# A change to a kernel

A Trainium2 kernel in Tile for eight cores. Each change is traced through the code before it is run; then its result is given, and at the end why.

## The inputs

From the reference program:

~~~python
kernel_name = 'mk_cond_resid_d2_seqx_r2_08221c'
~~~

The reference program's inputs, by name, type and shape, before any split over the cores:

~~~text
x: bfloat16 [4, 1024, 1024]
cond_2048: bfloat16 [4, 1024]
L0_cond_W_emb: bfloat16 [1024, 2048]
L0_cond_b_emb: bfloat16 [2048]
L0_cond_g_norm: bfloat16 [1024]
L0_cond_W_qkv: bfloat16 [1024, 3072]
L0_cond_g_q: bfloat16 [64]
L0_cond_g_k: bfloat16 [64]
L0_cond_W_out: bfloat16 [1024, 1024]
L1_cond_b: bfloat16 [1024]
~~~

## The kernel

This version passes the check below.

~~~python
import concourse.bass as bass
import concourse.tile as tile
from concourse import mybir
from concourse.libnrt import PhysicalAddress, get_dma_mask_from_physical, logical_to_physical_core_id
from concourse.masks import make_identity
BF = mybir.dt.bfloat16
F32 = mybir.dt.float32
A = mybir.AluOpType
AF = mybir.ActivationFunctionType
POOL = mybir.EngineType.Pool
SP = mybir.EngineType.SP
ALL = ("core_a", "core_b", "hbm")
PAIR = ("core_a", "core_b")
def input_shard_spec():
    return {
        "x": (PAIR, None, None),
        "L0_cond_W_emb": (None, ALL),
        "L0_cond_W_out": (None, "hbm"),
        "L1_cond_b": ("hbm",),
    }
def _target(arm, r):
    base = arm.logical - arm.logical % 8
    phys = logical_to_physical_core_id(base + r, arm.node_id_4)
    pa = PhysicalAddress.from_phys(phys, node_id=arm.node_id_4)
    return pa, get_dma_mask_from_physical(arm.pa.phys, phys)
def kernel(tc, ins, outs):
    nc = tc.nc
    x, cond = ins["x"], ins["cond_2048"]
    We, be = ins["L0_cond_W_emb"], ins["L0_cond_b_emb"]
    gn, Wqkv = ins["L0_cond_g_norm"], ins["L0_cond_W_qkv"]
    gq, gk = ins["L0_cond_g_q"], ins["L0_cond_g_k"]
    Wo, b1 = ins["L0_cond_W_out"], ins["L1_cond_b"]
    out = outs[0]
    pieces = [(0, 2), (256, 2), (512, 2), (768, 1), (896, 1)]
    gath0 = nc.dram_tensor("gath0", [128, 7, 2, 512], BF, kind="Internal")
    qb = [(0, 256), (256, 256), (512, 256), (768, 128), (896, 128)]
    sq_blk = [(0, 512), (512, 256), (768, 128), (896, 128)]
    trips = [(0, 0, 4), (1, 0, 4), (2, 0, 4), (3, 0, 4), (4, 0, 3), (4, 3, 4)]
    pid = nc.partition_id()
    half = pid & 1
    ENG = mybir.EngineType
    with (
        tc.sbuf_pool(name="sb", bufs=1) as sb,
        tc.sbuf_pool(name="wk", bufs=2) as wk,
        tc.sbuf_pool(name="pt", bufs=3) as pt,
        tc.psum_pool(name="psS", bufs=2) as psS,
        tc.psum_pool(name="psA", bufs=4) as psA,
        tc.manual_schedule(engines={ENG.PE, ENG.Activation, ENG.DVE, ENG.Pool, ENG.SP}),
    ):
        ident = sb.tile([128, 128], BF, name="ident")
        rows = [sb.tile([128, 128], BF, name=f"rows{i}") for i in range(2)]
        We_s = wk.tile([128, 8, 256], BF, name="We_s", tag="We", bufs=1)
        xt = [sb.tile([128, 1024], BF, name=f"xt{i}") for i in range(8)]
        Wall = wk.tile([128, 6, 8, 256], BF, name="Wall", tag="W", bufs=1)
        W_s = [[Wall[:, 2 * i + j] for j in range(2)] for i in range(2)]
        Wv = Wall[:, 4:6].rearrange("p a k c -> p (a k c)").rearrange("p (k c) -> p k c", k=8)
        Wo_s = [sb.tile([128, 4, 512], BF, name=f"Wo{i}") for i in range(2)]
        b1_s = sb.tile([128, 512], BF, name="b1_s")
        oT = [sb.tile([128, 4, n], BF, name=f"oT{i}") for i, (_, n) in enumerate(qb)]
        peer = [sb.tile([128, p1 - p0, qb[b][1]], BF, name=f"peer{i}") for i, (b, p0, p1) in enumerate(trips)]
        ssr = sb.tile([128, 8, 2], F32, name="ssr")
        ost = [None, None] + [sb.tile([128, n, 512], BF, name=f"ost{i + 2}") for i, (_, n) in enumerate(pieces[2:])]
        for t in rows:
            nc.vector.memset(t[:], 0.0)
        nc.scalar.dma_start(out=rows[0][0:32, :], in_=cond[:, :].rearrange("b (k c) -> (b k) c", c=128))
        nc.scalar.preload_act_table_set("natural_log_exp_and_others")
        nc.sync.dma_start(out=We_s[:], in_=We[:, :].rearrange("(k p) c -> p k c", p=128))
        nc.scalar.dma_start(out=rows[1][0:16, :], in_=be[:].rearrange("(r c) -> r c", c=128))
        nc.scalar.dma_start(out=rows[1][16:24, :], in_=gn[:].rearrange("(r c) -> r c", c=128))
        for w, g in enumerate((gq, gk)):
            nc.scalar.dma_start(
                out=rows[1][24 + w : 25 + w, :].rearrange("a (d c) -> a d c", d=2),
                in_=g[:].rearrange("(a d c) -> a d c", a=1, d=1).broadcast_to([1, 2, 64]),
            )
        xr = x[0, :, :].rearrange("(n p) d -> p n d", p=128)
        Wr = Wqkv[:, :].rearrange("(k p) c -> p k c", p=128)
        for i in range(4):
            nc.sync.dma_start(out=xt[i][:], in_=xr[:, i, :])
        for w in (1, 0):
            nc.sync.dma_start(out=W_s[w][0][:], in_=Wr[:, :, bass.ds(half * 512 + 1024 * w, 256)])
        for i in range(4, 8):
            nc.sync.dma_start(out=xt[i][:], in_=xr[:, i, :])
        nc.sync.dma_start(out=Wv[:], in_=Wr[:, :, bass.ds(half * 512 + 2048, 512)])
        for w in range(2):
            nc.sync.dma_start(out=W_s[w][1][:], in_=Wr[:, :, bass.ds(half * 512 + 1024 * w + 256, 256)])
        nc.sync.dma_start(
            out=Wo_s[0][:], in_=Wo[bass.ds(half * 512, 512), :].rearrange("(k p) c -> p k c", p=128)
        )
        nc.sync.dma_start(
            out=Wo_s[1][:], in_=Wo[bass.ds(512 - half * 512, 512), :].rearrange("(k p) c -> p k c", p=128)
        )
        nc.sync.dma_start(out=b1_s[:], in_=b1[:].rearrange("(a c) -> a c", a=1).broadcast_to([128, 512]))
        make_identity(nc, ident[:])
        e6 = sb.tile([128, 1], F32, name="e6")
        nc.vector.memset(e6[:], 1e-6)
        with tc.collective(
            replica_groups=[list(range(8))],
            shared_outs=[ssr[:]],
            sems=1,
        ) as cc:
            cps = psA.tile([128, 128], BF, name="cps", tag="acc")
            nc.tensor.transpose(cps[:], rows[0][:], ident[:])
            condT = sb.tile([128, 8, 4], BF, name="condT")
            nc.vector.tensor_copy(condT[:], cps[:, 0:32].rearrange("p (b k) -> p k b", b=4))
            eps = psA.tile([128, 2, 4], F32, name="eps", tag="acc")
            for c in range(2):
                for k in range(8):
                    nc.tensor.matmul(
                        eps[:, c, :],
                        We_s[:, k, 128 * c : 128 * c + 128],
                        condT[:, k, :],
                        start=(k == 0),
                        stop=(k == 7),
                    )
            ssm = sb.tile([128, 2, 4, 2], F32, name="ssm")
            nc.vector.tensor_copy(ssm[:], eps[:].unsqueeze(3).broadcast_to([128, 2, 4, 2]))
            inc = cc.remote_dma_broadcast_einops(
                ssr[:],
                ssm[:].rearrange("p c b d -> p c (b d)"),
                remote_sem=cc.sems[0],
                rearrange="R p c S -> S p R c",
            )
            cc.wait_inc(cc.sems[0], inc, acquire=[ssr[:]])
            vps = psA.tile([128, 128], BF, name="vps", tag="acc")
            nc.tensor.transpose(vps[:], rows[1][:], ident[:])
            vec = sb.tile([128, 26], F32, name="vec")
            ssx = sb.tile([128, 8], F32, name="ssx")
            rx = sb.tile([128, 8], F32, name="rx")
            xnT = wk.tile([128, 8, 1024], BF, name="xnT", tag="xnT", bufs=1)
            dg = {}
            KO = (4, 5, 6, 7, 0, 1, 2, 3)
            def x_stats(i):
                scr = wk.tile([128, 1024], BF, name="scr", tag=f"scr{i % 2}", bufs=1)
                if i % 2 == 0:
                    nc.scalar.activation(scr[:], xt[i][:], AF.Square, accum_out=ssx[:, i : i + 1])
                else:
                    nc.vector.scalar_tensor_tensor(
                        scr[:], xt[i][:], 1.0, xt[i][:], A.mult, A.mult, accum_out=ssx[:, i : i + 1]
                    )
            def x_rms(i, n=1):
                sl = slice(i, i + n)
                nc.scalar.activation(rx[:, sl], ssx[:, sl], AF.Ln, scale=1.0 / 1024, bias=e6[:])
                nc.scalar.activation(rx[:, sl], rx[:, sl], AF.Exp, scale=-0.5)
                for j in range(i, i + n):
                    dg[j] = wk.tile([128, 128], BF, name=f"dg{j}", tag="dg", bufs=4)
                    r1 = rx[:, j : j + 1]
                    if j == 1:
                        nc.scalar.activation(dg[j][:], ident[:], AF.Identity, scale=r1)
                    else:
                        nc.vector.tensor_scalar(dg[j][:], ident[:], r1, None, A.mult)
            def x_tr(ps, i, db):
                c = 128 * (i % 4)
                nc.tensor.matmul(
                    ps[:, c : c + 128], xt[i][:, 128 * db : 128 * db + 128], dg[i][:], start=True, stop=True
                )
            def x_mod(ps, th, db):
                dst = xnT[:, db, 512 * th : 512 * th + 512]
                if db in (0, 1, 4, 6):
                    nc.vector.tensor_scalar(
                        dst, ps, s1[:, db : db + 1], ssb[:, 8 + db : 9 + db], A.mult, A.add
                    )
                else:
                    nc.scalar.activation(
                        dst, ps, AF.Identity, scale=s1[:, db : db + 1], bias=ssb[:, 8 + db : 9 + db]
                    )
            def x_banks(n):
                big = [psS.tile([128, 2, 512], F32, name="psxx", tag="S") for _ in range(2)]
                return [big[i // 2][:, i % 2, :] for i in range(4)] + [
                    psA.tile([128, 512], F32, name="psx", tag="acc")[:] for _ in range(n)
                ]
            x_stats(0)
            x_stats(1)
            nc.vector.tensor_copy(vec[:], vps[:, 0:26])
            x_rms(0)
            x_stats(2)
            x_stats(3)
            for i in range(1, 4):
                x_rms(i)
            ssb = sb.tile([128, 16], F32, name="ssb")
            nc.vector.tensor_tensor(ssb[:], ssr[:].rearrange("p r c -> p (r c)"), vec[:, 0:16], A.add)
            s1 = sb.tile([128, 8], F32, name="s1")
            nc.vector.scalar_tensor_tensor(s1[:], ssb[:, 0:8], 1.0, vec[:, 16:24], A.add, A.mult)
            psx = x_banks(4)
            for i in range(4):
                for db in KO:
                    x_tr(psx[db], i, db)
            for db in KO:
                x_mod(psx[db], 0, db)
            msk = sb.tile([128, 4], BF, name="msk")
            gg = sb.tile([128, 1], F32, name="gg")
            g8 = sb.tile([128, 1], F32, name="g8")
            nc.gpsimd.tensor_tensor(gg[:], vec[:, 24:25], vec[:, 25:26], A.mult)
            nc.gpsimd.tensor_scalar(g8[:], gg[:], 0.125, None, A.mult)
            nc.gpsimd.tensor_tensor(gg[:], gg[:], gg[:], A.mult)
            nc.gpsimd.memset(msk[:], 0.0)
            for hh in range(2):
                sl = slice(64 * hh, 64 * hh + 64)
                nc.gpsimd.memset(msk[sl, hh : hh + 1], 1.0)
                nc.gpsimd.tensor_copy(msk[sl, 2 + hh : 3 + hh], gg[sl, :])
            V = sb.tile([128, 8, 8, 65], BF, name="V")
            nc.gpsimd.memset(V[:, :, :, 64:65], 1.0)
            xpT = sb.tile([128, 4, 1027], BF, name="xpT")
            nc.gpsimd.memset(xpT[:, :, 0:3], 0.0)
            dgc = sb.tile([128, 4, 4, 128], BF, name="dgc")
            wc = sb.tile([128, 4, 4], F32, name="wc")
            nc.gpsimd.tensor_copy(wc[:], condT[:, bass.ds((nc.gpsimd.partition_id() & 1) * 4, 4), :])
            nc.gpsimd.tensor_scalar(wc[:, :, 3:4], wc[:, :, 3:4], 1.0, None, A.add)
            def add_o(m):
                blk = Wo_s[0][:, m, 128 * m : 128 * m + 128]
                nc.gpsimd.tensor_tensor(blk, blk, ident[:], A.add)
            def taps(m):
                for j in range(4):
                    nc.gpsimd.tensor_scalar(dgc[:, m, j, :], ident[:], wc[:, m, j : j + 1], None, A.mult)
            qT = [sb.tile([128, 1024], BF, name=f"qT{p}") for p in range(4)]
            kT = [sb.tile([128, 1024], BF, name=f"kT{p}") for p in range(4)]
            rq = sb.tile([128, 2, 4, 4, 2], BF, name="rq")
            G = sb.tile([128, 2, 4, 4, 2], F32, name="G")
            raw, sq, rb = {}, {}, {}
            def U(p, w, th, late=False):
                ps = psA.tile([128, 512], F32, name="psq", tag="acc")
                for i, k in enumerate(KO):
                    nc.tensor.matmul(
                        ps[:],
                        W_s[w][p // 2][:, k, 128 * (p % 2) : 128 * (p % 2) + 128],
                        xnT[:, k, 512 * th : 512 * th + 512],
                        start=(i == 0),
                        stop=(i == 7),
                    )
                def evac():
                    sq[p, w, th] = wk.tile([128, 512], BF, name="sq", tag="sq", bufs=5)
                    raw[p, w, th] = wk.tile([128, 512], BF, name="raw", tag="raw", bufs=6)
                    nc.scalar.activation(sq[p, w, th][:], ps[:], AF.Square)
                    nc.vector.tensor_copy(raw[p, w, th][:], ps[:])
                if late:
                    return evac
                evac()
            def N1(p, w, th):
                n = 2 if w else 4
                ssq = psA.tile([128, 4, n], F32, name="ssq", tag="acc")
                for i in range(4):
                    nc.tensor.matmul(
                        ssq[:, i, :], sq[p, w, th][:, 128 * i : 128 * i + 128], msk[:, 0:n], start=True, stop=True
                    )
                ln = wk.tile([128, 4, 2], F32, name="ln", tag="ln")
                nc.scalar.activation(ln[:], ssq[:, :, 0:2], AF.Ln, scale=1.0 / 64, bias=e6[:])
                if w:
                    r = wk.tile([128, 4, 2], BF, name="r", tag="r")[:]
                else:
                    r = rq[:, th, p, :, :]
                nc.scalar.activation(r, ln[:], AF.Exp, scale=-0.5)
                if not w:
                    nc.vector.tensor_copy(G[:, th, p, :, :], ssq[:, :, 2:4])
                rb[p, w, th] = wk.tile([128, 4, 2, 64], BF, name="rb", tag="rb", bufs=4)
                nc.gpsimd.tensor_copy(rb[p, w, th][:], r.unsqueeze(3).broadcast_to([128, 4, 2, 64]))
            def N2(p, w, th):
                R = psA.tile([128, 512], F32, name="R", tag="acc")
                for i in range(4):
                    nc.tensor.matmul(
                        R[:, 128 * i : 128 * i + 128], rb[p, w, th][:, i, :, :], ident[:], start=True, stop=True
                    )
                sl = slice(512 * th, 512 * th + 512)
                if w:
                    nc.vector.tensor_tensor(kT[p][:, sl], raw[p, w, th][:], R[:], A.mult)
                else:
                    nc.vector.scalar_tensor_tensor(qT[p][:, sl], raw[p, w, th][:], g8[:], R[:], A.mult, A.mult)
            def VU(t):
                ps = psA.tile([128, 512], F32, name="psv", tag="acc")
                for k in range(8):
                    nc.tensor.matmul(
                        ps[:],
                        xnT[:, k, 128 * t : 128 * t + 128],
                        Wv[:, k, :],
                        start=(k == 0),
                        stop=(k == 7),
                    )
                nc.vector.tensor_copy(V[:, t, :, 0:64], ps[:].rearrange("p (h d) -> p h d", h=8))
            PT = {}
            def S(p, s, kts):
                q0, n = sq_blk[s]
                if (p, s) not in PT:
                    g = {512: 1, 256: 2, 128: 4}[n]
                    t = pt.tile([128, g, 8, 2, n], BF, name="PT", tag="PT")
                    for a in range(g):
                        PT[p + a, s] = t[:, a]
                g = 512 // n
                for k0 in kts[::g]:
                    ps = psS.tile([128, 2, g, n], F32, name="S", tag="S")
                    for j in range(g):
                        for hh in range(2):
                            sl = slice(64 * hh, 64 * hh + 64)
                            nc.tensor.matmul(
                                ps[:, hh, j, :],
                                kT[p][sl, 128 * (k0 + j) : 128 * (k0 + j) + 128],
                                qT[p][sl, q0 : q0 + n],
                                start=True,
                                stop=True,
                            )
                    nc.scalar.activation(
                        PT[p, s][:, k0 : k0 + g, :, :].rearrange("p j h q -> p h j q"), ps[:], AF.Exp
                    )
            def SH(p, b):
                S(p, 0, (2 * b, 2 * b + 1))
            def SQ(p, s, b):
                S(p, s, tuple(range(4 * b, 4 * b + 4)))
            o_t = {}
            def PV(p, b):
                q0, n = qb[b]
                s = max(i for i, (r, _) in enumerate(sq_blk) if r <= q0)
                c0, n = q0 - sq_blk[s][0], n // 128
                o = o_t[p, b] = wk.tile([128, 2, 128], BF, name="o", tag="o", bufs=4)
                ps = psA.tile([128, 2, 2, 65], F32, name="pso", tag="acc")
                for hh in range(2):
                    for a in range(n):
                        for kt in range(8):
                            nc.tensor.matmul(
                                ps[:, hh, a, :],
                                PT[p, s][:, kt, hh, c0 + 128 * a : c0 + 128 * a + 128],
                                V[:, kt, 2 * p + hh, :],
                                start=(kt == 0),
                                stop=(kt == 7),
                            )
                rc = wk.tile([128, 2, 2, 1], F32, name="rc", tag="rc")
                nc.vector.reciprocal(rc[:, :, 0:n, :], ps[:, :, 0:n, 64:65])
                nc.vector.tensor_tensor(
                    o[:, 0:n, :].rearrange("p a (h d) -> p h a d", h=2),
                    ps[:, :, 0:n, 0:64],
                    rc[:, :, 0:n, :].broadcast_to([128, 2, n, 64]),
                    A.mult,
                )
            def OT(p, b):
                n = qb[b][1]
                tp = psA.tile([128, 256], BF, name="tp", tag="acc")
                for a in range(n // 128):
                    nc.tensor.transpose(tp[:, 128 * a : 128 * a + 128], o_t[p, b][:, a, :], ident[:])
                nc.vector.tensor_copy(oT[b][:, p, :], tp[:, 0:n])
            def send_o(i):
                b, p0, p1 = trips[i]
                for arm in tc.SwitchCoreId([POOL], n=128):
                    pa, mask = _target(arm, (arm.logical % 8) ^ 1)
                    cc.remote_dma(
                        peer[i][:],
                        oT[b][:, p0:p1, :],
                        remote_sem=cc.sems[i],
                        pid=pa.pnc,
                        routing_id=pa.rid,
                        dma_engine_mask=mask,
                    )
                    cc.wait_inc(cc.sems[i], bin(mask).count("1"), acquire=[peer[i][:]])
            ops = {}
            pe_half = nc.tensor.partition_id() & 1
            def OPa(b, m, np=4):
                t0, n = qb[b]
                ps = ops[b, m] = psA.tile([128, 512], F32, name="psu", tag="acc")
                ms = slice(128 * m, 128 * m + 128)
                for p in range(np):
                    nc.tensor.matmul(ps[:, 0:n], Wo_s[0][:, p, ms], oT[b][:, p, :], start=(p == 0), stop=False)
                for i in range(n // 128):
                    nc.tensor.matmul(
                        ps[:, 128 * i : 128 * i + 128],
                        xt[t0 // 128 + i][:, bass.ds(pe_half * 512 + 128 * m, 128)],
                        ident[:],
                        start=False,
                        stop=False,
                    )
            def OPb(i, m):
                b, p0, p1 = trips[i]
                t0, n = qb[b]
                ps = ops[b, m]
                ms = slice(128 * m, 128 * m + 128)
                for p in range(p0, p1):
                    nc.tensor.matmul(ps[:, 0:n], Wo_s[1][:, p, ms], peer[i][:, p - p0, :], start=False, stop=(p == 3))
                if p1 == 4:
                    if n == 256 or m % 2:
                        nc.scalar.copy(xpT[:, m, 3 + t0 : 3 + t0 + n], ps[:, 0:n])
                    else:
                        nc.vector.tensor_copy(xpT[:, m, 3 + t0 : 3 + t0 + n], ps[:, 0:n])
            def OPc(b, m):
                n = qb[b][1]
                nc.tensor.matmul(
                    ops[b, m][:, 0:n], Wo_s[0][:, 3, 128 * m : 128 * m + 128], oT[b][:, 3, :], start=False, stop=False
                )
            def OP(b, m):
                OPa(b, m)
                OPb(b, m)
            def CV(t):
                for pc, (r0, n) in enumerate(pieces):
                    if r0 <= 128 * t < r0 + 128 * n:
                        break
                i = t - r0 // 128
                ps = psA.tile([128, 512], F32, name="psc", tag="acc")
                t0 = 128 * t
                for m in range(4):
                    for j in range(4):
                        nc.tensor.matmul(
                            ps[:, 128 * m : 128 * m + 128],
                            xpT[:, m, t0 + j : t0 + j + 128],
                            dgc[:, m, j, :],
                            start=(j == 0),
                            stop=(j == 3),
                        )
                nc.vector.tensor_tensor(ost[pc][:, i, :], ps[:], b1_s[:], A.add)
            cva = {}
            ost01 = wk.tile([128, 2, 2, 512], BF, name="ost01", tag="We", bufs=1)
            ost[0:2] = ost01[:, 0], ost01[:, 1]
            pend = []
            def CVA(pc, m):
                t0 = pieces[pc][0]
                if m == 0:
                    cva[pc] = wk.tile([128, 4, 256], BF, name="cvy", tag=f"scr{pc % 2}", bufs=1)
                acc = wk.tile([128, 256], F32, name="cvacc", tag="cvacc", bufs=3)
                nc.scalar.activation(acc[:], xpT[:, m, t0 : t0 + 256], AF.Identity, scale=wc[:, m, 0:1])
                pend.append((pc, m, acc))
            def CVD():
                while pend:
                    pc, m, acc = pend.pop(0)
                    t0 = pieces[pc][0]
                    for j in range(1, 4):
                        dst = cva[pc][:, m, :] if j == 3 else acc[:]
                        nc.vector.scalar_tensor_tensor(
                            dst, xpT[:, m, t0 + j : t0 + j + 256], wc[:, m, j : j + 1], acc[:], A.mult, A.add
                        )
            def CVT(pc):
                for i in range(2):
                    ps = psA.tile([128, 512], BF, name="psc", tag="acc")
                    for m in range(4):
                        nc.tensor.transpose(
                            ps[:, 128 * m : 128 * m + 128], cva[pc][:, m, 128 * i : 128 * i + 128], ident[:]
                        )
                    nc.vector.tensor_tensor(ost[pc][:, i, :], ps[:], b1_s[:], A.add)
            def OV(b, m):
                OP(b, m)
                CVD()
                CVA(b, m)
            def send_out(pc):
                r0, n = pieces[pc]
                orows = out[:, r0 : r0 + 128 * n, :].rearrange("b (i p) (h c) -> b h p i c", p=128, h=2)
                sem = cc.sems[6 + pc]
                for arm in tc.SwitchCoreId([POOL, SP], n=128):
                    r = arm.logical % 8
                    if r:
                        pa, mask = _target(arm, 0)
                        cc.remote_dma(
                            gath[pc][:, r - 1, :, :],
                            ost[pc][:],
                            remote_sem=sem,
                            pid=pa.pnc,
                            routing_id=pa.rid,
                            dma_engine_mask=mask,
                        )
                    else:
                        tot = sum(
                            bin(get_dma_mask_from_physical(_target(arm, k)[0].phys, arm.pa.phys)).count("1")
                            for k in range(1, 8)
                        )
                        nc.sync.dma_start(out=orows[0, 0], in_=ost[pc][:])
                        cc.wait_inc(sem, tot, acquire=[gath[pc]])
                        nc.sync.dma_start(out=orows[0, 1], in_=gath[pc][:, 0, :, :])
                        if n == 1:
                            nc.sync.dma_start(
                                out=out[1:4, r0 : r0 + 128, :].rearrange("b p (h c) -> p b h c", h=2),
                                in_=gath[pc][:, 1:7, 0, :].rearrange("p (b h) c -> p b h c", h=2),
                            )
                        else:
                            for k in range(2, 8):
                                nc.sync.dma_start(out=orows[k // 2, k % 2], in_=gath[pc][:, k - 1, :, :])
            e1 = U(0, 1, 0, True)
            e2 = U(0, 0, 0, True)
            e3 = U(1, 1, 0, True)
            for i in range(4, 8):
                x_stats(i)
            x_rms(4, 4)
            e1()
            psx = x_banks(0)
            for db in range(4):
                for i in range(4, 8):
                    x_tr(psx[db], i, db)
            e2()
            e3()
            N1(0, 1, 0)
            N1(0, 0, 0)
            for db in range(4):
                x_mod(psx[db], 1, db)
            def x_late(db):
                ps = psA.tile([128, 512], F32, name="psx", tag="acc")
                for i in range(4, 8):
                    x_tr(ps, i, db)
                x_mod(ps[:], 1, db)
            U(1, 0, 0)
            x_late(4); x_late(5)
            N2(0, 1, 0)
            VU(0)
            N2(0, 0, 0)
            x_late(6); x_late(7)
            VU(1)
            SH(0, 0); U(0, 1, 1); N1(1, 1, 0); N1(1, 0, 0)
            SH(0, 1); U(1, 1, 1); N1(0, 1, 1); N2(1, 1, 0); VU(2); N2(0, 1, 1); N2(1, 0, 0)
            SH(0, 2); VU(3); N1(1, 1, 1)
            SH(0, 3); VU(4); N2(1, 1, 1)
            SH(1, 0); VU(5); U(2, 1, 0)
            SH(1, 1); VU(6); N1(2, 1, 0)
            SH(1, 2); U(2, 0, 0); N2(2, 1, 0)
            SH(1, 3); VU(7); N1(2, 0, 0); U(2, 1, 1); N2(2, 0, 0)
            SH(2, 0); PV(0, 0); N1(2, 1, 1); U(3, 1, 0); N2(2, 1, 1)
            SH(2, 1); PV(0, 1); U(3, 0, 0); N1(3, 1, 0)
            SH(2, 2); U(3, 1, 1); N2(3, 1, 0); N1(3, 0, 0); OT(0, 0)
            SH(2, 3); PV(1, 0); N1(3, 1, 1); N2(3, 0, 0); OT(0, 1); U(0, 0, 1)
            SH(3, 0); PV(1, 1); N1(0, 0, 1); N2(3, 1, 1); OT(1, 0); U(1, 0, 1)
            for m in range(4):
                add_o(m)
            SH(3, 1); N2(0, 0, 1); U(2, 0, 1); N1(1, 0, 1); OT(1, 1)
            SH(3, 2); PV(2, 0); N1(2, 0, 1); N2(1, 0, 1); U(3, 0, 1); N2(2, 0, 1)
            SH(3, 3); PV(2, 1); N1(3, 0, 1); OT(2, 0)
        g1 = wk.tile([128, 8, 2, 512], BF, name="g1", tag="xnT", bufs=1)
        gw = wk.tile([128, 24, 512], BF, name="gw", tag="W", bufs=1)
        g4 = sb.tile([128, 7, 1, 512], BF, name="g4")
        gath = [
            gath0[:, :, :, :],
            g1[:, 0:7],
            gw[:, 0:14].rearrange("p (k n) c -> p k n c", n=2),
            gw[:, 14:21].rearrange("p (k n) c -> p k n c", n=1),
            g4[:],
        ]
        with tc.collective(
            replica_groups=[list(range(8))], shared_outs=[*[t[:] for t in peer], *gath], sems=11
        ) as cc:
            SQ(0, 1, 0); PV(3, 0); OT(2, 1); N2(3, 0, 1)
            SQ(0, 1, 1); PV(3, 1); OT(3, 0)
            send_o(0)
            SQ(1, 1, 0); PV(0, 2); OT(3, 1)
            send_o(1)
            SQ(1, 1, 1); OV(0, 0); OT(0, 2); OV(0, 1)
            taps(0)
            SQ(2, 1, 0); PV(1, 2); OV(0, 2); OT(1, 2)
            taps(1)
            SQ(2, 1, 1); OV(0, 3); OV(1, 0)
            taps(2)
            SQ(3, 1, 0); PV(2, 2); OV(1, 1); OT(2, 2)
            taps(3)
            SQ(3, 1, 1); OV(1, 2); CVT(0)
            send_out(0)
            SQ(0, 2, 0); SQ(0, 2, 1); PV(3, 2); OV(1, 3); OT(3, 2)
            send_o(2)
            SQ(1, 2, 0); SQ(1, 2, 1); PV(0, 3); PV(1, 3); CVD(); OT(0, 3); CVT(1); OT(1, 3)
            send_out(1)
            SQ(2, 2, 0); SQ(2, 2, 1); OV(2, 0); OV(2, 1); PV(2, 3)
            SQ(3, 2, 0); SQ(3, 2, 1); OV(2, 2); OT(2, 3)
            SQ(0, 3, 0); SQ(0, 3, 1); PV(3, 3); OV(2, 3); OT(3, 3)
            send_o(3)
            CVD()
            SQ(1, 3, 0); SQ(1, 3, 1); PV(0, 4); CVT(2); OT(0, 4)
            send_out(2)
            SQ(2, 3, 0); SQ(2, 3, 1); PV(1, 4); OP(3, 0); OP(3, 1); OT(1, 4)
            SQ(3, 3, 0); SQ(3, 3, 1); PV(2, 4); OP(3, 2); OP(3, 3); OT(2, 4)
            send_o(4)
            CV(6)
            send_out(3)
            PV(3, 4)
            OPa(4, 0, 3)
            OPa(4, 1, 3)
            OT(3, 4)
            send_o(5)
            for m in range(2, 4):
                OPa(4, m, 3)
            for m in range(4):
                OPc(4, m)
                OPb(4, m)
            for m in range(4):
                OPb(5, m)
            CV(7)
            send_out(4)
~~~

## The check

Each version is built for the chip and then run in the instruction-level simulator with its race detector on. The run must end, and the outputs must be finite and agree with the reference within bounds. A version can fail by a data race, a semaphore race, a deadlock, NaN or inf, wrong values, a read of memory that it has not written, or a refusal by the build. The simulator fills memory that was never written with NaN and refuses most reads of bytes that still belong to an earlier tile. Tile gives a tile its slot at its first write; tiles of one tag take their slots in the order in which the code first writes them, while other ready work may be reordered; a deadlock over slots is found when the kernel is built.

## Change 1, to the kernel above

~~~diff
--- before.py
+++ after.py
@@ -18,6 +18,7 @@
         "L0_cond_W_out": (None, "hbm"),
         "L1_cond_b": ("hbm",),
     }
+LIMIT = 72.0
 def _target(arm, r):
     base = arm.logical - arm.logical % 8
     phys = logical_to_physical_core_id(base + r, arm.node_id_4)
@@ -35,7 +36,7 @@
     gath0 = nc.dram_tensor("gath0", [128, 7, 2, 512], BF, kind="Internal")
     qb = [(0, 256), (256, 256), (512, 256), (768, 128), (896, 128)]
     sq_blk = [(0, 512), (512, 256), (768, 128), (896, 128)]
-    trips = [(0, 0, 4), (1, 0, 4), (2, 0, 4), (3, 0, 4), (4, 0, 3), (4, 3, 4)]
+    trips = [(0, 0, 4), (1, 0, 4), (2, 0, 4), (3, 0, 4), (4, 0, 4)]
     pid = nc.partition_id()
     half = pid & 1
     ENG = mybir.EngineType
@@ -333,6 +334,72 @@
                 for a in range(n // 128):
                     nc.tensor.transpose(tp[:, 128 * a : 128 * a + 128], o_t[p, b][:, a, :], ident[:])
                 nc.vector.tensor_copy(oT[b][:, p, :], tp[:, 0:n])
+            ones = sb.tile([128, 1], BF, name="ones")
+            nc.gpsimd.memset(ones[:], 1.0)
+            nsafe = sb.tile([1, 2], mybir.dt.int32, name="nsafe")
+            safe = {}
+            def bound(th):
+                b2 = wk.tile([128, 32], F32, name="b2", tag="b2", bufs=1)
+                ok = wk.tile([128, 32], BF, name="ok", tag="ok", bufs=1)
+                r2 = rq[:, th].rearrange("p a i h -> p (a i h)")
+                nc.vector.tensor_tensor(b2[:], r2, r2, A.mult)
+                nc.vector.tensor_tensor(b2[:], b2[:], G[:, th].rearrange("p a i h -> p (a i h)"), A.mult)
+                nc.vector.tensor_scalar(ok[:], b2[:], LIMIT * LIMIT, None, A.is_le)
+                ps = psA.tile([1, 32], F32, name="nok", tag="acc")
+                nc.tensor.matmul(ps[:], ones[:], ok[:], start=True, stop=True)
+                nf = wk.tile([1, 1], F32, name="nf", tag="nf", bufs=1)
+                nc.vector.reduce_sum(nf[:], ps[:], axis=mybir.AxisListType.X)
+                nc.vector.tensor_copy(nsafe[:, th : th + 1], nf[:])
+                safe[th] = nc.values_load(
+                    nsafe[0:1, th : th + 1],
+                    engines=[ENG.PE, ENG.Activation, ENG.DVE],
+                    skip_runtime_bounds_check_because="a count, only compared",
+                )
+            def slow(th, items):
+                with tc.If(safe[th] < 4096):
+                    for p, b in items:
+                        q0, n = qb[b]
+                        for a in range(n // 128):
+                            osl = wk.tile([128, 4, 2, 64], BF, name="osl", tag="rb", bufs=4)
+                            for hh in range(2):
+                                sl = slice(64 * hh, 64 * hh + 64)
+                                ps = psS.tile([128, 2, 512], F32, name="S", tag="S")
+                                for j in range(2):
+                                    nc.tensor.matmul(
+                                        ps[:, j, :],
+                                        qT[p][sl, q0 + 128 * a : q0 + 128 * a + 128],
+                                        kT[p][sl, 512 * j : 512 * j + 512],
+                                        start=True,
+                                        stop=True,
+                                    )
+                                mx = wk.tile([128, 1], F32, name="mx", tag="mx", bufs=1)
+                                nc.vector.reduce_max(mx[:], ps[:].rearrange("p j k -> p (j k)"), axis=mybir.AxisListType.X)
+                                nc.vector.tensor_scalar(mx[:], mx[:], -1.0, None, A.mult)
+                                op = psA.tile([128, 2, 2, 65], F32, name="pso", tag="acc")
+                                for j in range(2):
+                                    e = wk.tile([128, 512], BF, name="e", tag="raw", bufs=6)
+                                    nc.scalar.activation(e[:], ps[:, j, :], AF.Exp, bias=mx[:])
+                                    tp = psA.tile([128, 512], BF, name="tp", tag="acc")
+                                    for i in range(4):
+                                        cs = slice(128 * i, 128 * i + 128)
+                                        nc.tensor.transpose(tp[:, cs], e[:, cs], ident[:])
+                                    et = wk.tile([128, 512], BF, name="et", tag="sq", bufs=5)
+                                    nc.vector.tensor_copy(et[:], tp[:])
+                                    for i in range(4):
+                                        kt = 4 * j + i
+                                        nc.tensor.matmul(
+                                            op[:, 0, 0, :],
+                                            et[:, 128 * i : 128 * i + 128],
+                                            V[:, kt, 2 * p + hh, :],
+                                            start=(kt == 0),
+                                            stop=(kt == 7),
+                                        )
+                                rc = wk.tile([128, 2, 2, 1], F32, name="rc", tag="rc")
+                                nc.vector.reciprocal(rc[:, 0, 0, :], op[:, 0, 0, 64:65])
+                                nc.vector.tensor_scalar(osl[:, 0, hh, :], op[:, 0, 0, 0:64], rc[:, 0, 0, :], None, A.mult)
+                            tp = psA.tile([128, 256], BF, name="tp", tag="acc")
+                            nc.tensor.transpose(tp[:, 0:128], osl[:, 0, :, :].rearrange("p h d -> p (h d)"), ident[:])
+                            nc.vector.tensor_copy(oT[b][:, p, 128 * a : 128 * a + 128], tp[:, 0:128])
             def send_o(i):
                 b, p0, p1 = trips[i]
                 for arm in tc.SwitchCoreId([POOL], n=128):
@@ -434,7 +501,7 @@
             def send_out(pc):
                 r0, n = pieces[pc]
                 orows = out[:, r0 : r0 + 128 * n, :].rearrange("b (i p) (h c) -> b h p i c", p=128, h=2)
-                sem = cc.sems[6 + pc]
+                sem = cc.sems[5 + pc]
                 for arm in tc.SwitchCoreId([POOL, SP], n=128):
                     r = arm.logical % 8
                     if r:
@@ -504,6 +571,7 @@
             SH(2, 1); PV(0, 1); U(3, 0, 0); N1(3, 1, 0)
             SH(2, 2); U(3, 1, 1); N2(3, 1, 0); N1(3, 0, 0); OT(0, 0)
             SH(2, 3); PV(1, 0); N1(3, 1, 1); N2(3, 0, 0); OT(0, 1); U(0, 0, 1)
+            bound(0)
             SH(3, 0); PV(1, 1); N1(0, 0, 1); N2(3, 1, 1); OT(1, 0); U(1, 0, 1)
             for m in range(4):
                 add_o(m)
@@ -521,13 +589,15 @@
             g4[:],
         ]
         with tc.collective(
-            replica_groups=[list(range(8))], shared_outs=[*[t[:] for t in peer], *gath], sems=11
+            replica_groups=[list(range(8))], shared_outs=[*[t[:] for t in peer], *gath], sems=10
         ) as cc:
-            SQ(0, 1, 0); PV(3, 0); OT(2, 1); N2(3, 0, 1)
-            SQ(0, 1, 1); PV(3, 1); OT(3, 0)
+            SQ(0, 1, 0); PV(3, 0); PV(3, 1); OT(2, 1); N2(3, 0, 1)
+            SQ(0, 1, 1); OT(3, 0); OT(3, 1)
+            slow(0, [(p, b) for b in (0, 1) for p in range(4)])
             send_o(0)
-            SQ(1, 1, 0); PV(0, 2); OT(3, 1)
             send_o(1)
+            SQ(1, 1, 0); PV(0, 2)
+            bound(1)
             SQ(1, 1, 1); OV(0, 0); OT(0, 2); OV(0, 1)
             taps(0)
             SQ(2, 1, 0); PV(1, 2); OV(0, 2); OT(1, 2)
@@ -539,32 +609,29 @@
             SQ(3, 1, 1); OV(1, 2); CVT(0)
             send_out(0)
             SQ(0, 2, 0); SQ(0, 2, 1); PV(3, 2); OV(1, 3); OT(3, 2)
+            slow(1, [(p, 2) for p in range(4)])
             send_o(2)
             SQ(1, 2, 0); SQ(1, 2, 1); PV(0, 3); PV(1, 3); CVD(); OT(0, 3); CVT(1); OT(1, 3)
             send_out(1)
             SQ(2, 2, 0); SQ(2, 2, 1); OV(2, 0); OV(2, 1); PV(2, 3)
             SQ(3, 2, 0); SQ(3, 2, 1); OV(2, 2); OT(2, 3)
             SQ(0, 3, 0); SQ(0, 3, 1); PV(3, 3); OV(2, 3); OT(3, 3)
+            slow(1, [(p, 3) for p in range(4)])
             send_o(3)
             CVD()
             SQ(1, 3, 0); SQ(1, 3, 1); PV(0, 4); CVT(2); OT(0, 4)
             send_out(2)
             SQ(2, 3, 0); SQ(2, 3, 1); PV(1, 4); OP(3, 0); OP(3, 1); OT(1, 4)
             SQ(3, 3, 0); SQ(3, 3, 1); PV(2, 4); OP(3, 2); OP(3, 3); OT(2, 4)
-            send_o(4)
+            PV(3, 4)
             CV(6)
             send_out(3)
-            PV(3, 4)
-            OPa(4, 0, 3)
-            OPa(4, 1, 3)
             OT(3, 4)
-            send_o(5)
-            for m in range(2, 4):
-                OPa(4, m, 3)
+            slow(1, [(p, 4) for p in range(4)])
+            send_o(4)
             for m in range(4):
-                OPc(4, m)
+                OPa(4, m)
+            for m in range(4):
                 OPb(4, m)
-            for m in range(4):
-                OPb(5, m)
             CV(7)
             send_out(4)
~~~

### Trace

1. The diff, hunk by hunk.
 - `LIMIT = 72.0`: a host constant.
 - `trips`: six entries become five; `peer[4]` becomes [128,4,128], and the old fifth and sixth pieces merge.
 - New tiles `ones` and `nsafe`; `bound(th)` with `b2`, `ok`, `nf`, a `psA` tile and register loads on PE, Activation and DVE.
 - `slow(th, items)`: a `tc.If` body using tags "rb", "S", "mx", "acc", "raw", "sq", "rc", rewriting `oT`.
 - `send_out`: `cc.sems[5 + pc]`; `sems=10`.
 - Schedule: `bound(0)`, `bound(1)`, `slow` calls, `PV(3, 1)` and `OT(3, 1)` moved, `PV(3, 4)` moved, tail without `OPc` and `OPb(5, m)`.

2. Semaphores. `send_o(i)` uses `cc.sems[i]`, i = 0..4. `send_out(pc)` uses 5..9. `sems=10` covers 0..9 without overlap. Each index still has one wait per core: `peer[i]`, or on the root, the gather. No index is shared between two calls.

3. Order of the cross-core waits. The old tail was send_o(4), send_out(3), send_o(5), send_out(4); the new one is send_out(3), send_o(4), send_out(4). Could core 0 wait in send_out(3) for something behind send_o(4)? Piece 3 comes from `CV(6)`, which reads `xpT` columns 768..898, hence tokens 765..895, filled by `OP(3, m)` from trip 3. None needs trip 4. In send_o(0) and send_o(1), each partner sends before it waits, in the same sequence. No cycle.

4. The merged trip. `OPb(4, m)` has p0=0, p1=4, so it reads `peer[4][:, 0..3, :]`, all sent by `oT[4][:, 0:4, :]` after four `OT(p, 4)`. `stop=(p == 3)` closes the group and `p1 == 4` evacuates. `OPa(4, m)` now uses np=4, so `OPc` is unneeded. Four `ops` tiles occupy the four "acc" slots; `OPb` needs no new one, and `CV(7)` comes after the evacuations. The `tp` of the last slow block is released by its DVE copy beforehand.

5. Data for `bound`. `G` and `rq` at th=0 are written by `N1(p, 0, 0)`, the last being `N1(3, 0, 0)` on the SH(2, 2) line, before `bound(0)`. At th=1 the last is `N1(3, 0, 1)` in the first collective, before `bound(1)`. Views [128,4,4,2] flatten to [128,32]. r²·G is the squared norm of the weighted normalised q; the normalised k has norm at most about 8, and 0.125 cancels it, so sqrt(b2) bounds the score and 72² is the matching limit.

6. The count. `ones` [128,1] against `ok` [128,32] gives [1,32], each at most 128; the sum is 4096 when all are safe, exact in fp32 and converted into `nsafe`. `safe[th] < 4096` is false then. The matmul has bf16 operands and fp32 PSUM output; `reduce_sum` reads one PSUM tensor. GpSimd only fills `ones`, in SBUF. All are legal. Each `nsafe` column is written before its own load.

7. The branch body, first trip (p=0, b=0, a=0, hh=0). `ps` is [128,2,512], two banks, each matmul filling one. `reduce_max` covers 1024 keys; the negated `mx` is the Exp bias. `e` is [q, 512 keys]; four transposes fill `tp` in bf16, matching the input dtype. `et` then has keys on partitions, and eight matmuls accumulate kt=0..7 into `op[:, 0, 0, :]`, with column 64 the sum from the ones column of `V`. The transposes go to another tile, hence another bank; the Trainium skill's PSUM page confines a first matmul's bit clearing to its own bank, so the open group survives. `osl[:, 0, hh, :]` for both hh is written before the 128-wide transpose. Last trip (p=3, b=4): n=128, a=0 only, writes `oT[4][:, 3, 0:128]`. In range.

8. Slots inside the branch. At most `op` plus one `tp` of "acc" must be held. Is an acc tile open across a `slow`? Before slow(0) there is no `OPa`; before the others every `OV` or `OP` has evacuated, and PV and OT tiles have DVE readers ahead. "raw" and "sq": the last outside user is `N2(3, 0, 1)` and `N1(3, 0, 1)`, both before slow(0). "rb": last used by `N2(3, 0, 1)` too. "S" has two slots, with Activation readers ahead of the branch. `pend` may keep one `cvacc` across slow(1); its DVE work follows the branch and nothing inside needs that tag. No cycle.

9. Does each `slow` run after every `OT` it overwrites? Batch 0,1: OT(3, 0) and OT(3, 1) are on the preceding line, OT(2, 1) on the one before. Batch 2 has OT(3, 2), batch 3 has OT(3, 3), batch 4 has OT(3, 4), all ahead. The copies are DVE writes, and `send_o` reads `oT` after; the dependencies come from Tile, for a skipped branch too as far as the printed lines show.

10. Tag "o" has four slots. With PV(3, 0) and PV(3, 1) issued together, (2,1), (3,0), (3,1) are live: three. "PT": PV(3, 1) moves earlier and only frees sooner. For PV(3, 4), `PT[3, 3]` is filled by `SQ(3, 3, 1)` ahead of it, and OT(2, 4) precedes it.

11. SBUF space, per partition. Large tiles:
 - ident 256, rows 512, We 4096, xt 16384, Wall 24576: 45824.
 - Wo 8192, b1 1024, oT 8192, peer 8192, ost 4096: 75520.
 - xnT 16384, scr 4096, dg 1024: 97024.
 - V 8320, xpT 8224, dgc 4096, qT and kT 16384: 134048.
 - sq 5120, raw 6144, rb 4096, PT 49152: 198560.
 - o 2048, cvacc 3072, g4 7168: 210848.
 - small tiles padded to 32: about 1248, giving 212096.
 The growth is ones 32, nsafe 32, b2 128, ok 64, nf 32, mx 32 = 320, giving 212416. The Trainium skill's SBUF page leaves about 208 KiB, so about 400 bytes remain. Tight, and a reserve unseen in these lines could matter; the printed sum fits.

12. Weighing. No certain fault stands. The riskiest new access is the conditional rewrite of `oT` ahead of the remote send; it is closed by the ordering of `slow` before `send_o` in tracked accesses. The remaining doubts are the narrow SBUF margin and how the builder takes a conditional on three engines under manual scheduling. The forecast is that it passes.

Verdict before the run: it passes the check (chance of passing: 73 in 100).

### Result

The version passed the check.

## Why change 1 passed

A near version deadlocked:

~~~text
concourse.bass_interp.DeadlockException: Deadlock detected!
Tile tp_7000 (needed by I-6989, BassTileConditionalBlock from kernel.py::359) is waiting for a slot of tag 'acc' of pool 'psA' (bufs=4); only 2 of that tag's slots are held (by psu_6976, psu_6981), but this control-flow block can't start until as many are free as its body uses.
If the tiles on a line above must be live at the same time, raise bufs= for their tag or give some of them another tag.
Core 0, ins I-7066, BassTileSwitchBlock from kernel.py::405 deadlocked waiting for instruction I-7065, InstTensorCopy from kernel.py::402 to complete in instruction I-7066
[cut]
~~~

From that version to this one:

~~~diff
--- before.py
+++ after.py
@@ -37,5 +37,5 @@
     qb = [(0, 256), (256, 256), (512, 256), (768, 128), (896, 128)]
     sq_blk = [(0, 512), (512, 256), (768, 128), (896, 128)]
-    trips = [(0, 0, 4), (1, 0, 4), (2, 0, 4), (3, 0, 4), (4, 0, 3), (4, 3, 4)]
+    trips = [(0, 0, 4), (1, 0, 4), (2, 0, 4), (3, 0, 4), (4, 0, 4)]
     pid = nc.partition_id()
     half = pid & 1
@@ -502,5 +502,5 @@
                 r0, n = pieces[pc]
                 orows = out[:, r0 : r0 + 128 * n, :].rearrange("b (i p) (h c) -> b h p i c", p=128, h=2)
-                sem = cc.sems[6 + pc]
+                sem = cc.sems[5 + pc]
                 for arm in tc.SwitchCoreId([POOL, SP], n=128):
                     r = arm.logical % 8
@@ -590,5 +590,5 @@
         ]
         with tc.collective(
-            replica_groups=[list(range(8))], shared_outs=[*[t[:] for t in peer], *gath], sems=11
+            replica_groups=[list(range(8))], shared_outs=[*[t[:] for t in peer], *gath], sems=10
         ) as cc:
             SQ(0, 1, 0); PV(3, 0); PV(3, 1); OT(2, 1); N2(3, 0, 1)
@@ -624,21 +624,14 @@
             SQ(2, 3, 0); SQ(2, 3, 1); PV(1, 4); OP(3, 0); OP(3, 1); OT(1, 4)
             SQ(3, 3, 0); SQ(3, 3, 1); PV(2, 4); OP(3, 2); OP(3, 3); OT(2, 4)
-            slow(1, [(p, 4) for p in range(3)])
-            send_o(4)
+            PV(3, 4)
             CV(6)
             send_out(3)
-            PV(3, 4)
-            OPa(4, 0, 3)
-            OPa(4, 1, 3)
             OT(3, 4)
-            slow(1, [(3, 4)])
-            send_o(5)
-            for m in range(2, 4):
-                OPa(4, m, 3)
+            slow(1, [(p, 4) for p in range(4)])
+            send_o(4)
             for m in range(4):
-                OPc(4, m)
+                OPa(4, m)
+            for m in range(4):
                 OPb(4, m)
-            for m in range(4):
-                OPb(5, m)
             CV(7)
             send_out(4)
~~~

The weakest place is the `tc.If` inside `slow`, whose body takes `psA` tiles of tag "acc" (four slots): `op`, the `tp` of the inner loop and the closing `tp`. The rule comes from the message: the "control-flow block can't start until as many are free as its body uses". The near version ran `OPa(4, 0, 3)` and `OPa(4, 1, 3)` before `slow(1, [(3, 4)])`. Two `psu` tiles then held slots, and the two left were too few.

Those tiles are freed only by the evacuation under `if p1 == 4` in `OPb(5, m)`. That reads `peer[5]`, which the `wait_inc` in `send_o(5)` acquires; `send_o(5)` is placed after the `slow` in the same program and sends from `oT[4]`, which the block may rewrite. The message closes the ring: `tp_7000` needs slots held by `psu_6976` and `psu_6981`, and the switch block of line 405, the arm loop of `send_o`, waits for the `InstTensorCopy` of line 402, the closing copy into `oT` in the body of `slow`.

Here `(4, 0, 4)` makes the trip whole, and `OPa(4, m)` follows `slow(1, [(p, 4) for p in range(4)])` and `send_o(4)`. Before every `slow`, each opened `psu` has its evacuation already issued. The kernel before the change could hold two `psu` tiles there because none of its control-flow blocks (the `tc.SwitchCoreId` arms) takes a tile of tag "acc".

On a chip. No chip run of this version is shown, and a pass in the simulator leaves that open.

The trace in hindsight. The outcome was reached by the right question: step 8 asked "Is an acc tile open across a `slow`?" and found none, which the code confirms. Its premise is false: "At most `op` plus one `tp` of "acc" must be held" makes two, yet the near version stopped with two of four slots free, so more than two are required.

Step 3 is false in "tokens 765..895, filled by `OP(3, m)`": 765..767 come from `OV(2, m)`. Its "each partner sends before it waits" is loose, as it puts a wait inside `send_o`: `cc.wait_inc` executes nothing there and holds no engine, and the later reads of `peer` in `OPb` wait. The finding of no cycle stands.

Step 11's sums recount to 212416, about 400 bytes spare; the pass settles that doubt and the builder's acceptance of the conditional. Whether any `slow` body executed is not shown.

To carry over. When a conditional block is added to a Tile kernel, check every tag its body uses for tiles still live across it, counting the slots the block demands at entry rather than those its body holds at one moment, and see whether their release depends on work after the block.
